# A change to a kernel

A Trainium2 kernel in raw Bass. Each change is traced through the code before it is run; then its result is given, and at the end why.

## The inputs

The reference program's inputs, by name, type and shape:

~~~text
x: float32 [1, 48, 128, 128]
L0_conv_qkv_w: float32 [144, 48]
L0_conv_dw_w: float32 [144, 1, 3, 3]
L0_conv_proj_w: float32 [48, 48]
L0_conv_temperature: float32 [1, 1, 1]
L1_conv_w_in: float32 [288, 48]
L1_conv_w_dw: float32 [288, 1, 3, 3]
L1_conv_fft_mask: float32 [288, 1, 1, 8, 5]
L1_conv_w_out: float32 [48, 144]
L2_conv_A_log: float32 [192, 192]
L2_conv_D_param: float32 [192]
L2_conv_W_B: float32 [192, 192]
L2_conv_b_B: float32 [192]
L2_conv_W_C: float32 [192, 192]
L2_conv_b_C: float32 [192]
L2_conv_W_dt: float32 [192, 192]
L2_conv_b_dt: float32 [192]
L3_conv_w1_off: float32 [48, 48, 3, 3]
L3_conv_b1_off: float32 [48]
L3_conv_w2_off: float32 [4, 48, 1, 1]
L3_conv_b2_off: float32 [4]
L3_conv_w1_mod: float32 [48, 48, 3, 3]
L3_conv_b1_mod: float32 [48]
L3_conv_w2_mod: float32 [48, 48, 1, 1]
L3_conv_b2_mod: float32 [48]
~~~

## The kernel

This version passes the check below. Parts that the changes do not touch are left out, as marked.

~~~python
import numpy as np
from contextlib import ExitStack
import concourse.bass as bass
from concourse import mybir
F32 = mybir.dt.float32
BF16 = mybir.dt.bfloat16
F16 = mybir.dt.float16
I32 = mybir.dt.int32
U32 = mybir.dt.uint32
ALU = mybir.AluOpType
ACT = mybir.ActivationFunctionType
AX = mybir.AxisListType
ds = bass.ds
# ... lines 14 to 21 left out
BLK = 512
P = 128
# ... lines 24 to 26 left out
    def sb(self, name, shape, dt=F32):
        return self.ctx.enter_context(self.nc.sbuf_tensor(f"{self.tag}_{name}", shape, dt))
# ... lines 29 to 121 left out
def wait_past(eng, sem, value):
    if not isinstance(value, int) or value > 0:
        eng.wait_ge(sem, value)
# ... lines 125 to 130 left out
        rows = x_split[0:SPAN, ds((row0 + dy) * W, 4 * W)].rearrange("c (r w) -> c r w", w=W)
        o0, o1 = max(0, -dx), W - max(0, dx)
        for half in range(2):
# ... lines 134 to 145 left out
QUADS = KQUARTER // KT
UNITS = 2 * QUADS
# ... lines 148 to 165 left out
        ln = Names(nc, layer, "a")
# ... lines 167 to 194 left out
        scale = n.sb("scale", [P, 2 * C + 8])
# ... lines 196 to 199 left out
        loaded, proj_loaded, cleared, padded, prepared = (n.sem(s) for s in (
            "loaded", "proj_loaded", "cleared", "padded", "prepared"))
# ... lines 202 to 356 left out
    for k, (half, dy, dx, source) in enumerate(steps):
# ... lines 358 to 363 left out
def project_qkv(nc, image, norm, out_w, halves, values, x_split, x_pair, qk_split, v_split, ones, most):
    with ExitStack() as ctx:
# ... lines 366 to 369 left out
        unit = n.sb("unit", [SPAN, BLK])
# ... lines 371 to 378 left out
        cleared, x_high, lowered_dve, lowered_act, x_low = (n.sem(s) for s in (
            "cleared", "x_high", "lowered_dve", "lowered_act", "x_low"))
        qk_conv, v_conv, squared, norms, rooted, inverse, unit_ready, hi_ready, lo_ready = (n.sem(s) for s in (
            "qk_conv", "v_conv", "squared", "norms", "rooted", "inverse", "unit_ready", "hi_ready", "lo_ready"))
# ... lines 383 to 514 left out
        def _(act):
            def split_high(k):
                nc.scalar.activation(x_split[LO, QUARTERS[k]], image[HI, QUARTERS[k]], ACT.Identity, bias=shift,
                                     scale=rstd).then_inc(x_high, 1)
            def lower(k):
                nc.scalar.activation(image[LO, QUARTERS[k]], image[HI, QUARTERS[k]], ACT.Identity, bias=shift,
                                     scale=rstd).then_inc(lowered_act, 1)
# ... lines 522 to 550 left out
def attend(nc, image, halves, values, out_scale, bound, temp, stats):
    with ExitStack() as ctx:
# ... lines 553 to 565 left out
        sums = n.ps("sums", [P, 2, BLK])
# ... lines 567 to 628 left out
        def _(pe):
            def score(n):
                b, g, slot = n // QUADS, n % QUADS, n // QUADS % 2
                if g == 0:
                    pe.wait_ge(q_loaded[slot], 128 * (b // 2 + 1))
# ... lines 634 to 645 left out
            def weigh_high(u):
                b, g, slot = u // UNITS, u % UNITS, u // UNITS % 2
# ... lines 648 to 655 left out
            def weigh_low(u):
                g, slot = u % UNITS, u // UNITS % 2
# ... lines 658 to 671 left out
        def _(act):
# ... lines 673 to 679 left out
            for u in range(ALL_UNITS):
                act.wait_ge(scores_ready, u + 1)
                wait_past(act, used, u + 1 - RING)
                nc.scalar.activation(prob[:, u % RING, :], scores[:, u % SLOTS_S, :], ACT.Exp, bias=bound[:, 0:1],
                                     scale=temp[:, 0:1]).then_inc(prob_ready, 1)
# ... lines 685 to 688 left out
        def _(dve):
            def low(u):
# ... lines 691 to 734 left out
PATCH = 8
HALF = PATCH // 2
# ... lines 737 to 740 left out
SLAB = PATCH + 2
# ... lines 742 to 750 left out
def patch_filter_layer(nc, image, gmean, norm, sems, ident, d, stats, kept_image, kept):
    with ExitStack() as ctx:
# ... lines 753 to 776 left out
        loaded, masks_loaded, dwa_loaded, cleared, made = (n.sem(s) for s in (
            "loaded", "masks_loaded", "dwa_loaded", "cleared", "made"))
        staged, turned, turned_copied, spectrum, spectrum_copied, mixed, masked, inverted, placed, halo = (
            n.sem(s) for s in ("staged", "turned", "turned_copied", "spectrum", "spectrum_copied", "mixed", "masked",
# ... lines 781 to 785 left out
        def load_masks(sp):
            for dst, src in ((mask[0:64, :], d["mask"]), (mask[64:P, :], d["mask"]), (mask2[0:64, :], d["mask_mirror"]),
                             (mask2[64:P, :], d["mask_mirror"])):
                sp.dma_start(dst, src).then_inc(masks_loaded, 16)
# ... lines 790 to 804 left out
        def make_diagonals(act):
            act.wait_ge(dwa_loaded, 16)
            for t in range(TAPS):
                nc.scalar.activation(diag[:, t, :], ident[:, :], ACT.Copy, scale=dwa[:, t:t + 1]).then_inc(made, 1)
# ... lines 809 to 836 left out
        def _(pe):
            def depthwise(k, ph, taps):
                for t in taps:
# ... lines 840 to 843 left out
                    for out, row0, nrow in ((ps_d, 0, HALF), (ps_m, HALF, PE_ROWS - HALF)):
                        src = slab_a[:, ph, t // 3 + row0:t // 3 + row0 + nrow, t % 3:t % 3 + W]
# ... lines 846 to 858 left out
            def transform(r, hf, ph, conv, out):
# ... lines 860 to 878 left out
                for t in range(4):
                    wait_past(pe, masked, q * 4 + max(0, t - 1))
                    nc.tensor.matmul(ps_y[:, t % 2, 0:MIX], spec[:, t, :], w_in[:, :], start=True,
                                     stop=True).then_inc(mixed, 1)
                for b, c0 in ((0, 0), (1, P)):
                    use = hf * 3 + b
                    wait_past(pe, placed, q * 3 + b - 1)
                    for t in range(4):
                        if b == 0:
                            pe.wait_ge(masked, q * 4 + t + 1)
# ... lines 889 to 921 left out
        def _(act):
            def stage(r, hf):
                q = r * 2 + hf
                wait_past(act, turned, q)
                src = image[HI, ds(r * (PATCH * W) + W, PATCH * W)].rearrange(
                    "c (y p x) -> c p y x", y=PATCH, x=PATCH)[:, 8 * hf:8 * hf + 8]
                dst = staged_x.rearrange("c (p y x) -> c p y x", y=PATCH, x=PATCH)
                nc.scalar.activation(dst, src, ACT.Identity, bias=norm[HI, 1:2], scale=norm[HI, 0:1]).then_inc(staged, 1)
# ... lines 930 to 940 left out
            def place(r, hf, ph, b):
# ... lines 942 to 945 left out
                if b < 2:
                    slab = (slab_a, slab_b)[b]
                    dst = slab[:, ph, 2:SLAB, columns].rearrange("c y (p x) -> c y p x", x=PATCH)
                    src = ps_i[:, use % 2, :].rearrange("c (p y x) -> c y p x", y=PATCH, x=PATCH)
                else:
                    dst = slab_c[:, ph, 2:HALF + 2, columns].rearrange("c y (p x) -> c y p x", x=PATCH)
                    src = ps_i[0:SPAN, use % 2, 0:BLK // 2].rearrange("c (p y x) -> c y p x", y=HALF, x=PATCH)
                nc.scalar.copy(dst, src).then_inc(placed, 1)
# ... lines 954 to 1023 left out
        def _(dve):
            def tap(sem, acc, slab, w, k, t, ph, row0, nrow):
                if t > 0:
                    dve.wait_ge(sem, k * TAPS + t)
                src = slab[:, ph, row0 + t // 3:row0 + t // 3 + nrow, t % 3:t % 3 + W]
                out = acc[:, ph, 0:nrow, :]
                if t == 0:
                    ins = nc.vector.tensor_scalar(out, src, w[:, t:t + 1], None, ALU.mult)
                else:
                    ins = nc.vector.scalar_tensor_tensor(out=out, in0=src, scalar=w[:, t:t + 1], in1=out,
                                                         op0=ALU.mult, op1=ALU.add)
                ins.then_inc(sem, 1)
# ... lines 1036 to 1067 left out
            def count(j):
                dve.wait_ge(added, j + 2)
                nc.vector.bn_stats(stats[HI, ds(j, 1), :].rearrange("c a b -> c (a b)"),
                                   image[HI, ds(j * BLK + W, BLK)]).then_inc(counted, 1)
            def mix(r, hf):
                q = r * 2 + hf
                for t in range(4):
# ... lines 1075 to 1077 left out
                    nc.vector.tensor_tensor(ym[:, t, :], ps_y[:, t % 2, 0:MIX], mask[:, :], ALU.mult).then_inc(masked, 1)
# ... lines 1079 to 1129 left out
D = C * WIN * WIN
D1 = D - P
NT = H // WIN
L = NT * NT
HALF_D = D // 2
GD = 6
NG = D // GD
CH = 1024
# ... lines 1138 to 1145 stand in the diff
SIGMOID_1 = float(1.0 / (1.0 + np.exp(-1.0)))
def scan_layer(nc, image, gmean, norm, sems, ident, d, stats, kept_image, kept):
    parts = nc.dram_tensor("parts", [D, 2, 3, L], BF16, kind="Internal").ap()
    y_rows = nc.dram_tensor("y_rows", [D, L], F32, kind="Internal").ap()
# ... lines 1150 to 1156 stand in the diff
    return y_rows, skip_rows, kept_image, returned
def project_tokens(nc, image, gmean, norm, sems, d, b_c, parts, skip_rows, kept, stats):
    with ExitStack() as ctx:
        n = Names(nc, ctx, "t")
        w_bc = n.sb("w_bc", [SPAN, WIN, 4, P])
        w_dt = n.sb("w_dt", [SPAN, WIN, D])
        w_u = n.sb("w_u", [SPAN, WIN, D])
        bias_bc = n.sb("bias_bc", [P, 4])
# ... lines 1165 to 1169 left out
        first = n.sb("first", [HALF_D, 2, BLK])
# ... lines 1171 to 1173 left out
        both = n.sb("both", [HALF_D, 2, BLK])
        rest = n.sb("rest", [HALF_D, 2, 2, BLK])
        part = n.sb("part", [HALF_D, 2, 3, 2, BLK], BF16)
        names = ("loaded", "cleared", "paired_dve", "paired_act", "dt_ready", "u_ready", "bc_ready", "bc_copied",
                 "absolute", "exponential", "logarithm", "softened", "positive", "softplus", "delta_u", "skipped",
                 "split", "low_split", "skip_stored", "part_stored0", "part_stored1")
        (loaded, cleared, paired_dve, paired_act, dt_ready, u_ready, bc_ready, bc_copied,
         absolute, exponential, logarithm, softened, positive, softplus, delta_u, skipped,
         split, low_split, skip_stored, part_stored0, part_stored1) = (n.sem(s) for s in names)
        part_stored = [part_stored0, part_stored1]
        nblk = L // BLK
        nload = 9
        def load_weights(sp):
            for dst, src in ((bias_bc[:, :], d["b_bc"]), (bias_dt[:, :], d["b_dt"]), (skip_w[:, :], d["skip"])):
                sp.dma_start(dst, src).then_inc(loaded, 16)
            sp.wait_ge(cleared, 3)
            for dst, src in ((w_bc, d["w_bc"]), (w_dt, d["w_dt"]), (w_u, d["w_pick"])):
                for rows, places in ((LO, slice(0, WIN)), (HI, slice(WIN, 2 * WIN))):
                    sp.dma_start(dst[rows], src[:, places]).then_inc(loaded, 16)
            sp.wait_ge(kept, 16 * 2 * NPR)
            sp.wait_ge(loaded, 16 * nload)
# ... lines 1195 to 1203 stand in the diff
            pool.wait_ge(cleared, 7)
        group_norm(nc, "gn2", image, gmean, norm, sems, False, beside_sync=load_weights, beside_pool=clear,
                   stats_ready=stats)
        ps_b = n.ps("ps_b", [P, 4, BLK])
        ps_dt = n.ps("ps_dt", [HALF_D, 2, BLK])
        ps_u = n.ps("ps_u", [HALF_D, 2, BLK])
        block = ctx.enter_context(nc.Block())
# ... lines 1211 to 1214 left out
        def _(sp):
            def tokens(i):
                for half in range(2):
                    rows = slice(half * HALF_D, (half + 1) * HALF_D)
                    sp.wait_ge(skipped, i * 2 + half + 1)
                    sp.nop(nofuse=True)
                    sp.dma_start(skip_rows[rows, ds(i * BLK, BLK)], skip[:, :]).then_inc(skip_stored, 16)
                    for k in range(3):
                        if k < 2:
                            sp.wait_ge(split, i * 6 + half * 3 + (1, 3)[k])
# ... lines 1225 to 1227 left out
                        sp.dma_start(parts[rows, :, k, ds(i * BLK, BLK)], part[:, half, k, :, :]).then_inc(
# ... lines 1229 to 1235 left out
        def _(pool):
            def low_parts(i):
                for half in range(2):
                    nlow = i * 4 + half * 2
                    pool.wait_ge(split, i * 6 + half * 3 + 3)
# ... lines 1241 to 1248 left out
        def _(pe):
            def project(out, w, i):
                for b in range(WIN):
                    rows = image[0:SPAN, ds(i * (16 * W) + W, 16 * W)].rearrange(
# ... lines 1253 to 1256 left out
            def deltas(i, first=False):
                for half in range(2):
# ... lines 1259 to 1261 left out
                    f = slice(half * HALF_D, (half + 1) * HALF_D)
                    project(ps_dt[:, half, :], lambda b: w_dt[:, b, f], i).then_inc(dt_ready, 1)
            def inputs(i, first=False):
                for half in range(2):
                    if not first:
                        pe.wait_ge(skipped, (i - 1) * 2 + half + 1)
                    pe.nop(nofuse=True)
                    f = slice(half * HALF_D, (half + 1) * HALF_D)
                    project(ps_u[:, half, :], lambda b: w_u[:, b, f], i).then_inc(u_ready, 1)
# ... lines 1271 to 1277 stand in the diff
            pe.wait_ge(paired_act, 1)
            deltas(0, True)
            stats(0, True)
            pe.wait_ge(paired_dve, 5)
            pe.wait_ge(paired_act, 3)
            deltas(1)
            inputs(0, True)
# ... lines 1285 to 1291 left out
        def _(act):
            def first_absolute(i):
                act.wait_ge(dt_ready, i * 2 + 2)
                wait_past(act, softened, i * 2)
                for half in range(2):
                    nc.scalar.activation(first[:, half, :], ps_dt[:, half, :], ACT.Abs,
                                         bias=bias_dt[:, half:half + 1]).then_inc(absolute, 1)
            def second_absolute(j):
                act.wait_ge(softened, j * 2 + 2)
                wait_past(act, softplus, j * 2)
                for half in range(2):
                    nc.scalar.activation(second[:, half, :], once[:, half, :], ACT.Abs,
                                         bias=bias_two[:, half:half + 1]).then_inc(absolute, 1)
            def exponentials(i, levels):
                for level, t in levels:
                    act.wait_ge(absolute, i * 4 + level * 2 + 2)
                    nc.scalar.activation(t[:, :, :], t[:, :, :], ACT.Exp, scale=-1.0).then_inc(exponential, 1)
            def logarithms(i, levels):
                for level, t in levels:
                    act.wait_ge(exponential, i * 2 + level + 1)
                    nc.scalar.activation(t[:, :, :], t[:, :, :], ACT.Ln, bias=1.0).then_inc(logarithm, 1)
            def copy_stats(i, ks):
# ... lines 1314 to 1326 stand in the diff
                first_absolute(i)
                exponentials(i, levels)
                copy_stats(i, (0, 1))
                logarithms(i, levels)
                copy_stats(i, (2, 3))
            act.sem_inc(absolute, 2)
            act.sem_inc(exponential, 1)
            act.sem_inc(logarithm, 1)
            for k in (0, 2, 3):
                nc.scalar.activation(rows_of(HI, k, 1), rows_of(HI, k, 1), ACT.Identity, bias=norm[HI, 1:2],
                                     scale=norm[HI, 0:1]).then_inc(paired_act, 1)
# ... lines 1338 to 1349 left out
        def _(dve):
# ... lines 1351 to 1363 left out
            def finish(j):
                for half in range(2):
# ... lines 1366 to 1369 left out
                    wait_past(dve, split, nsplit)
# ... lines 1371 to 1376 left out
                    nc.vector.tensor_scalar(skip[:, :], ps_u[:, half, :], skip_w[:, half:half + 1], SIGMOID_1,
# ... lines 1378 to 1380 left out
                    nc.vector.tensor_copy(part[:, half, 0, :, :], both[:, :, :]).then_inc(split, 1)
                    dve.wait_ge(split, nsplit + 1)
                    wait_past(dve, low_split, j * 4 + half * 2 - 2)
                    nc.vector.tensor_tensor(rest[:, half, :, :], both[:, :, :], part[:, half, 0, :, :],
                                            ALU.subtract).then_inc(split, 1)
                    dve.wait_ge(split, nsplit + 2)
                    nc.vector.tensor_copy(part[:, half, 1, :, :], rest[:, half, :, :]).then_inc(split, 1)
# ... lines 1388 to 1391 left out
            for k, part_k, a in ((1, LO, 0), (1, HI, 1), (2, LO, 0), (3, LO, 0)):
                pair(part_k, k, a)
# ... lines 1394 to 1400 left out
                finish(i - 1)
                rectify(i)
            finish(nblk - 1)
def scan(nc, image, d, b_c, parts, y_rows, kept_image, returned):
    with ExitStack() as ctx:
        n = Names(nc, ctx, "h")
# ... lines 1407 to 1421 stand in the diff
        y = n.ps("y", [P, BLK])
        picked = n.ps("picked", [P, BLK])
        loaded, decayed, negated = n.sem("loaded"), n.sem("decayed"), n.sem("negated")
        y_stored = [n.sem("y_stored0"), n.sem("y_stored1")]
        rows_loaded = [n.sem("rows_loaded0"), n.sem("rows_loaded1")]
        names = ("delta_ready", "du_ready", "du_copied", "keep_ready", "drive_ready", "state_ready", "unit_ready",
                 "extracted", "selected", "y_copied")
        (delta_ready, du_ready, du_copied, keep_ready, drive_ready, state_ready, unit_ready, extracted, selected,
         y_copied) = (n.sem(s) for s in names)
        with nc.Block() as block:
            @block.sync
            def _(sp):
                for dst, src in ((decay[:, :], d["a_log"]), (spread_f, d["spread"]), (diagonal[:, :], d["diagonal"]),
                                 (pick[:, :], d["pick"])):
                    sp.dma_start(dst, src).then_inc(loaded, 16)
                sp.wait_ge(loaded, 64)
            @block.scalar
# ... lines 1439 to 1442 left out
            def _(dve):
# ... lines 1444 to 1446 left out
                nc.vector.memset(picked[:, :], 0.0).then_inc(negated, 1)
# ... lines 1448 to 1454 left out
        halves = [slice(h * BLK, (h + 1) * BLK) for h in range(CH // BLK)]
        @block.sync
        def _(sp):
            def load(g, c):
                wait_past(sp, delta_ready, g * STEPS + SLOTS * (c - 1))
                wait_past(sp, du_ready, g * STEPS + SLOTS * (c - 1))
                sp.nop(nofuse=True)
                src = parts[ds(g * GD, GD), :, :, c * CH:(c + 1) * CH].rearrange("f a p l -> (f a p) l")
                sp.dma_start(rows[0:ROWS_G, c % 2, :], src).then_inc(rows_loaded[c % 2], 16)
# ... lines 1464 to 1474 stand in the diff
                        load(g, c)
                    if c >= 2:
                        for half in range(2):
                            store(g, c - 2, half)
                    elif not first:
                        for half in range(2):
                            store(g - 1, NCH + c - 2, half)
            load(0, 0)
            load(0, 1)
            group(0, first=True)
            with sp.Fori(1, NG) as g:
                group(g)
            for c in range(NCH - 2, NCH):
# ... lines 1488 to 1494 stand in the diff
                s, c, slot = g * STEPS + k, k // SLOTS % NCH, k % SLOTS
                if slot == 0:
                    pe.wait_ge(rows_loaded[c % 2], (g * (NCH // 2) + k // SLOTS // 2 + 1) * 16)
                wait_past(pe, state_ready, s - 1)
                for cols in halves:
                    last = nc.tensor.matmul(keep[:, k % 2, cols], spread[:, 0, slot, :], rows[:, c % 2, cols],
                                            start=True, stop=True)
                last.then_inc(delta_ready, 1)
            def delta_u(g, k):
                s, c, slot = g * STEPS + k, k // SLOTS % NCH, k % SLOTS
                if slot == 0:
                    pe.wait_ge(rows_loaded[c % 2], (g * (NCH // 2) + k // SLOTS // 2 + 1) * 16)
                wait_past(pe, du_copied, s)
                for cols in halves:
                    last = nc.tensor.matmul(du[:, cols], spread[:, 1, slot, :], rows[:, c % 2, cols],
# ... lines 1510 to 1545 stand in the diff
                for k in range(STEPS):
                    if not last or k + 2 < STEPS:
                        delta_u(g, k + 2)
                    if not last or k + 1 < STEPS:
                        delta(g, k + 1)
                    slot_steps(g, k // SLOTS, k % SLOTS, first)
            delta_u(0, 0)
            delta(0, 0)
            delta_u(0, 1)
            for g in range(NG):
                group(g, first=g == 0, last=g == NG - 1)
            for k in range(SLOTS):
                slot_steps(NG, 0, k)
        @block.scalar
        def _(act):
            def copy_du(g, k):
                s = g * STEPS + k
                act.wait_ge(du_ready, s + 1)
                wait_past(act, drive_ready, s - 2)
                nc.scalar.copy(du_sb[k % 3], du[:, :]).then_inc(du_copied, 1)
            def exponential(g, k):
                s = g * STEPS + k
                act.wait_ge(delta_ready, s + 1)
                nc.scalar.activation(keep[:, k % 2, :], keep[:, k % 2, :], ACT.Exp,
# ... lines 1570 to 1578 stand in the diff
                        copy_du(g, k + 2)
                    if not last or k + 1 < STEPS:
                        exponential(g, k + 1)
                    c, slot = k // SLOTS, k % SLOTS
                    if slot in (5, 8) and not (first and c == 0):
                        gy, cy = (g, c - 1) if c else (g - 1, NCH - 1)
                        copy_y(gy, cy, (slot - 5) // 3)
# ... lines 1586 to 1588 left out
            for g in range(NG):
                group(g, first=g == 0, last=g == NG - 1)
            act.wait_ge(state_ready, NG * STEPS)
            act.wait_ge(unit_ready, (NG * NCH - 1) * UNITS_Y)
            for k in range(2):
                px = slice(k * NPIX // 4, (k + 1) * NPIX // 4)
                act.dma_start(image[HI, W + px.start:W + px.stop], kept_image[:, px]).then_inc(returned[k], 16)
            for half in range(2):
                copy_y(NG - 1, NCH - 1, half)
        @block.vector
        def _(dve):
            def recur(g, k):
                s, c, slot = g * STEPS + k, k // SLOTS, k % SLOTS
                if slot == 0:
                    wait_past(dve, unit_ready, (g * NCH + c - 1) * UNITS_Y)
                dve.wait_ge(drive_ready, s + 1)
                dve.wait_ge(keep_ready, s + 1)
                initial = 0.0 if c == 0 else state[1 - c % 2][:, slot, CH - 1:CH]
                nc.vector.tensor_tensor_scan(out=state[c % 2][:, slot, :], data0=keep[:, k % 2, :],
# ... lines 1608 to 1624 stand in the diff
                    recur(g, k)
            for g in range(NG):
                group(g, first=g == 0)
            for slot in range(SLOTS):
                slot_extract(NG, 0, slot)
        @block.gpsimd
        def _(pool):
            def group(g):
                for k in range(STEPS):
                    s, c, slot = g * STEPS + k, k // SLOTS, k % SLOTS
                    pool.wait_ge(du_copied, s + 1)
                    wait_past(pool, state_ready, s - 2)
                    b = b_c[0 if slot < GD else 1]
                    nc.gpsimd.tensor_tensor(drive[k % 3], du_sb[k % 3], b[:, c * CH:(c + 1) * CH],
                                            ALU.mult).then_inc(drive_ready, 1)
            for g in range(NG):
# ... lines 1641 to 1662 left out
NTILE, PER = L // P, 4
NSUM = NTILE // PER
def box_layer(nc, image, gmean, norm, sems, ident, d, stats, out, y_rows, skip_rows, kept_image, returned):
    cells = nc.dram_tensor("cells", [NPIX, PAIR_ROW], F32, kind="Internal").ap()
    with ExitStack() as ctx:
# ... lines 1668 to 1674 left out
        b1 = n.sb("b1", [SPAN, 1])
# ... lines 1676 to 1682 left out
        columns, running, down = table_part[:, 0], table_part[:, 1], table_part[:, 2:4]
# ... lines 1684 to 1697 left out
        (cleared, loaded, absolute, made, summed, weights_made, rows_scaled, weights_split) = (n.sem(name) for name in (
            "cleared", "loaded", "absolute", "made", "summed", "weights_made", "rows_scaled", "weights_split"))
# ... lines 1700 to 1708 left out
        weighed, reduced, divided, turned, added, stored = (n.sem(name) for name in (
            "weighed", "reduced", "divided", "turned", "added", "stored"))
        pads = (slice(0, W), slice((1 + H) * W, (2 + H) * W))
        with ExitStack() as joining, nc.Block() as block:
# ... lines 1713 to 1726 left out
            def _(sp):
# ... lines 1728 to 1734 left out
                for dst, src in ((w1[:, :, LO], d["w1_off"]), (w1[:, :, HI], d["w1_mod"]), (b1[LO, :], d["b1_off"]),
# ... lines 1736 to 1739 left out
                    sp.dma_start(dst, src).then_inc(loaded, 16)
# ... lines 1741 to 1745 left out
            def _(pool):
# ... lines 1747 to 1752 left out
                def make(ins):
                    ins.then_inc(made, 1)
# ... lines 1755 to 1783 left out
            def _(pe):
                for k in range(NTILE):
# ... lines 1786 to 1790 left out
                    for place in range(4):
                        src = y_in[:, g % 2, k % PER, :].rearrange("p (c q) -> p q c", q=4)[:, place]
# ... lines 1793 to 1801 left out
            def _(dve):
# ... lines 1803 to 1808 left out
                for k in range(NTILE):
# ... lines 1810 to 1812 left out
                    for a in range(WIN):
                        px = image[HI, W + k * 4 * W:W + (k + 1) * 4 * W].rearrange(
                            "c (y a x b) -> c a y x b", a=WIN, b=WIN, x=NT)[:, a]
                        src = turned_y[:, k % 4, 2 * a:2 * a + 2, :].rearrange("c b (y x) -> c y x b", x=NT)
                        nc.vector.tensor_tensor(px, src, px, ALU.add).then_inc(y_added, 1)
# ... lines 1818 to 1830 left out
        def split_weights(pool):
            inv = row_scale[:, SPAN:2 * SPAN]
            nc.gpsimd.tensor_tensor(w1, w1, inv.unsqueeze(1).broadcast_to([C, 9, SPAN]), ALU.mult).then_inc(weights_made, 1)
# ... lines 1834 to 1848 left out
        def _(sp):
# ... lines 1850 to 1854 left out
            for i in range(NGROUP):
                sp.wait_ge(added, i + 1)
                sp.dma_start(out[:, i * BLK:(i + 1) * BLK], image[HI, i * BLK + W:(i + 1) * BLK + W]).then_inc(stored, 16)
            sp.wait_ge(stored, 16 * NGROUP)
# ... lines 1859 to 1943 left out
        def _(act):
            def split_high(k):
                nc.scalar.activation(x_split[LO, quarters[k]], image[HI, quarters[k]], ACT.Identity, bias=norm[HI, 1:2],
                                     scale=norm[HI, 0:1]).then_inc(x_high, 1)
            def lower(k):
                nc.scalar.activation(image[LO, quarters[k]], image[HI, quarters[k]], ACT.Identity, bias=norm[HI, 1:2],
                                     scale=norm[HI, 0:1]).then_inc(lower_act, 1)
            def activate(i):
                act.wait_ge(convolved, i + 1)
                wait_past(act, headed, i - 1)
                nc.scalar.activation(act1[:, i % 2, :], ps_c[:, i % 2, :], ACT.Gelu, bias=b1[:, 0:1],
                                     scale=back[:, 0:1]).then_inc(activated, 1)
# ... lines 1956 to 1969 left out
            for split in w_split:
                nc.scalar.copy(split[HI, :, :], split[LO, :, :]).then_inc(weights_split, 1)
# ... lines 1972 to 1994 left out
        def _(dve):
# ... lines 1996 to 2025 left out
            def row(y):
# ... lines 2027 to 2029 left out
                nc.vector.tensor_tensor(prod[:, :, :], got[:, s, :].rearrange("p (k c) -> p k c", c=C),
                                        weight[:, y, :].unsqueeze(2).broadcast_to([P, 16, C]), ALU.mult).then_inc(weighed, 1)
# ... lines 2032 to 2088 left out
class Boxes:
# ... lines 2090 to 2102 left out
        self.part = n.sb("x_part", [P, r, 2, 2, 2])
        self.area = n.sb("x_area", [P, H])
    def then(self, ins):
        self.count += 1
        ins.then_inc(self.step, 1)
# ... lines 2108 to 2112 left out
        rows = slice(y0, y1)
# ... lines 2114 to 2139 left out
    def weights(self, y0, y1):
        nc, then, r = self.nc, self.then, y1 - y0
        edge, pos, cell, fraction, part, size = (self.edge[:, 0:r], self.pos[:, 0:r], self.cell[:, 0:r], self.above[:, 0:r],
                                                 self.part[:, 0:r], self.size[:, 0:r])
        rows = slice(y0, y1)
# ... lines 2145 to 2152 left out
        for ey in range(2):
            for dy in range(2):
                dst = self.weight[:, rows, 8 * ey:8 * ey + 8].rearrange("p y (e b s) -> p y e b s", b=2, s=2)
# ... lines 2156 to 2161 left out
    def scales(self, p):
        rows = slice(p * PIECE_Y, (p + 1) * PIECE_Y)
# ... lines 2164 to 2166 left out
        self.then(tt(scales, scales, self.area[:, rows].unsqueeze(2).broadcast_to([P, PIECE_Y, C]), ALU.mult))
        self.then(self.nc.vector.reciprocal(scales, scales))
def real_fourier(m=PATCH):
    half = m // 2
# ... lines 2171 to 2173 left out
    y, x = np.meshgrid(np.arange(m), np.arange(m), indexing="ij")
    rows, freqs = [], []
    for ky, kx in pairs:
        a = 2 * np.pi * (ky * y + kx * x) / m
        rows += [np.cos(a).ravel() * np.sqrt(2) / m, np.sin(a).ravel() * np.sqrt(2) / m]
        freqs += [(ky, kx)] * 2
    for ky, kx in alone:
        rows.append(np.cos(2 * np.pi * (ky * y + kx * x) / m).ravel() / m)
        freqs.append((ky, kx))
    return np.array(rows), freqs
def constants():
    basis, _ = real_fourier()
    two = np.zeros((P, P))
    two[0:64, 0:64] = two[64:P, 64:P] = basis
    pixel = (np.arange(W, dtype=np.float32) + np.float32(0.5)) / np.float32(W) * np.float32(2) - np.float32(1)
    group = np.zeros((SPAN, SPAN), np.float32)
    group[64:, 64:] = np.kron(np.eye(C // 3), np.full((3, 3), 1 / 3))
    spread = np.zeros((GD, 2, 3, 2, SLOTS, P), np.float32)
    for f in range(GD):
        low, columns = (f, slice(0, HALF_K)) if f < GD // 2 else (f - GD // 2, slice(HALF_K, P))
        for kind in range(2):
            spread[f, kind, :, kind, f, :] = 1
            spread[f, kind, :, kind, GD + low, columns] = 1
# ... lines 2197 to 2203 stand in the diff
            pick[c, place, c, place] = 1
    pick = pick.reshape(C, 4, D)
    return {
        "gmean": group,
        "ident": np.eye(P, dtype=np.float32),
# ... lines 2209 to 2215 stand in the diff
        "fourier_fwd": np.ascontiguousarray(two.T).astype(np.float32),
    }
def mix_order(a, axis):
    a = np.moveaxis(a, axis, -1)
    out = np.zeros(a.shape[:-1] + (MIX,), a.dtype)
    out[..., 0:P] = a[..., 0:P]
    out[..., P:2 * P] = a[..., HID:HID + P]
# ... lines 2223 to 2225 left out
def host_layout(i):
    f = np.ascontiguousarray
# ... lines 2228 to 2232 left out
    def tiles(w):
        return np.stack([w[..., 0:P], np.concatenate([w[..., P:D]] * 2, -1)], -2)
    a = i["L2_conv_A_log"]
    first = a[:, 0:P].reshape(NG, GD, P)
    last = a[:, P:D].reshape(NG, 2, GD // 2, D1).transpose(0, 2, 1, 3).reshape(NG, GD // 2, P)
    a_log = np.concatenate([first, last], 1).reshape(NG * SLOTS, P).T
# ... lines 2239 to 2288 left out
        rows = scan_layer(nc, image, gmean, norm, sems, ident, d, stats, kept_image, kept)
# ... lines 2290 to 2301 left out
~~~

## The check

Each version is built for the chip and then run in the instruction-level simulator with its race detector on. The run must end, and the outputs must be finite and agree with the reference within bounds. A version can fail by a data race, a semaphore race, a deadlock, NaN or inf, wrong values, a read of memory that it has not written, or a refusal by the build. The simulator fills memory that was never written with NaN and refuses most reads of bytes that still belong to an earlier tile.

## Change 1, to the kernel above

~~~diff
--- before.py
+++ after.py
@@ -1138,8 +1138,12 @@
 NCH = L // CH
 SLOTS = GD + GD // 2
 STEPS = SLOTS * NCH
-TB = 32
+TB = 16
 UNIT = GD * TB
+HALF_UNITS = 4
+PAIRS = BLK // (2 * TB)
+PADDED = PAIRS * 3 * TB
+SECTIONS = BLK // (HALF_UNITS * TB)
 UNITS_Y = CH // P
 ROWS_G = GD * 2 * 3
 HALF_K = P // 2
@@ -1150,7 +1154,7 @@
     skip_rows = nc.dram_tensor("skip_rows", [D, L], F32, kind="Internal").ap()
     with ExitStack() as layer:
         ln = Names(nc, layer, "s")
-        b_c = [ln.sb(name, [P, L]) for name in ("b0", "b1", "c0", "c_even", "c_odd")]
+        b_c = [ln.sb(name, [P, L]) for name in ("b0", "b1")] + [ln.sb(name, [P, L // BLK, PADDED]) for name in ("c0", "c1")]
         project_tokens(nc, image, gmean, norm, sems, d, b_c, parts, skip_rows, kept, stats)
         returned = [ln.sem(f"returned{k}") for k in range(4)]
         scan(nc, image, d, b_c, parts, y_rows, kept_image, returned)
@@ -1195,9 +1199,10 @@
         def clear(pool):
             for t in (w_bc[:, :, :, :], w_dt[:, :, :], w_u[:, :, :]):
                 nc.gpsimd.memset(t, 0.0).then_inc(cleared, 1)
-            for k, t in enumerate((b_c[3][HALF_K:P, :], b_c[4][0:HALF_K, :])):
+            for k, t in enumerate((b_c[2], b_c[3])):
                 pool.wait_ge(cleared, 3 + k)
-                nc.gpsimd.memset(t, 0.0).then_inc(cleared, 1)
+                gaps = t[:, :, :].rearrange("p h (j e t) -> p (h j) e t", e=3, t=TB)[:, :, 1, :]
+                nc.gpsimd.memset(gaps, 0.0).then_inc(cleared, 1)
             pool.wait_ge(loaded, 16 * nload)
             nc.gpsimd.tensor_scalar(bias_neg[:, :], bias_dt[:, :], -1.0, None, ALU.mult).then_inc(cleared, 1)
             nc.gpsimd.tensor_scalar(bias_two[:, :], bias_dt[:, :], 2.0, None, ALU.mult).then_inc(cleared, 1)
@@ -1271,7 +1276,7 @@
             def stats(i, first=False):
                 for k in range(4):
                     if not first:
-                        pe.wait_ge(bc_copied, (i - 1) * 5 + (1, 2, 3, 5)[k])
+                        pe.wait_ge(bc_copied, (i - 1) * 4 + k + 1)
                     pe.nop(nofuse=True)
                     project(ps_b[:, k, :], lambda b: w_bc[:, b, k, :], i).then_inc(bc_ready, 1)
             pe.wait_ge(paired_dve, 1)
@@ -1314,13 +1319,13 @@
                 for k in ks:
                     act.wait_ge(bc_ready, i * 4 + k + 1)
                     act.nop(nofuse=True)
-                    if k < 3:
-                        nc.scalar.activation(b_c[k][:, ds(i * BLK, BLK)], ps_b[:, k, :], ACT.Identity,
-                                             bias=bias_bc[:, k:k + 1]).then_inc(bc_copied, 1)
+                    dst, src = b_c[k], ps_b[:, k, :]
+                    if k < 2:
+                        dst = dst[:, ds(i * BLK, BLK)]
                     else:
-                        for to, part_k in ((3, slice(0, HALF_K)), (4, slice(HALF_K, P))):
-                            nc.scalar.activation(b_c[to][part_k, ds(i * BLK, BLK)], ps_b[part_k, k, :], ACT.Identity,
-                                                 bias=bias_bc[part_k, k:k + 1]).then_inc(bc_copied, 1)
+                        dst = dst[:, ds(i, 1), :].rearrange("p h (j e t) -> p (h j) e t", e=3, t=TB)[:, :, 0:3:2, :]
+                        src = src.rearrange("p (e j t) -> p j e t", e=2, t=TB)
+                    nc.scalar.activation(dst, src, ACT.Identity, bias=bias_bc[:, k:k + 1]).then_inc(bc_copied, 1)
             levels = ((0, second), (1, first))
             def step(i):
                 second_absolute(i - 1)
@@ -1407,15 +1412,15 @@
         decay = n.sb("decay", [P, NG * SLOTS])
         spread = n.sb("spread", [P, 2, SLOTS, P], BF16)
         diagonal = n.sb("diagonal", [P, TB])
-        pick = n.sb("pick", [P, 4])
+        pick = n.sb("pick", [P, SECTIONS])
         rows = n.sb("rows", [P, 2, CH], BF16)
         state_odd = n.sb("state_odd", [P, SLOTS, CH])
-        y_sb = n.sb("y_sb", [P, 2, UNIT])
+        y_sb = n.sb("y_sb", [P, HALF_UNITS * UNIT])
         room = [image[:, W + k * CH:W + (k + 1) * CH] for k in range(NPIX // CH)]
         state_even = image[:, W:W + SLOTS * CH].rearrange("p (s t) -> p s t", t=CH)
         state = [state_even, state_odd[:, :, :]]
         drive, du_sb = room[SLOTS:SLOTS + 3], room[SLOTS + 3:SLOTS + 6]
-        masked = [room[SLOTS + 6][:, k * 2 * UNIT:(k + 1) * 2 * UNIT] for k in range(2)]
+        masked = [room[SLOTS + 6][:, k * HALF_UNITS * UNIT:(k + 1) * HALF_UNITS * UNIT] for k in range(2)]
         spread_f = state_odd[0:ROWS_G, 0:2 * SLOTS * P // CH + 1, :].rearrange("p s t -> p (s t)")[:, 0:2 * SLOTS * P]
         keep = n.ps("keep", [P, 2, CH])
         du = n.ps("du", [P, CH])
@@ -1464,11 +1469,10 @@
             def store(g, c, half):
                 sp.wait_ge(y_copied, (g * NCH + c) * 2 + half + 1)
                 sp.nop(nofuse=True)
-                for q in range(4):
-                    t0 = c * CH + half * BLK + q * P
-                    dst = y_rows[ds(g * GD, GD), t0:t0 + P].rearrange("f (b t) -> b f t", t=TB)
-                    sp.dma_start(dst, y_sb[32 * q:32 * q + 4, half, :].rearrange(
-                        "b (f t) -> b f t", t=TB)).then_inc(y_stored[half], 16)
+                t0, run = c * CH + half * BLK, HALF_UNITS * TB
+                dst = y_rows[ds(g * GD, GD), t0:t0 + BLK].rearrange("f (r x) -> r f x", x=run)
+                src = y_sb[32 * half:32 * half + SECTIONS, :].rearrange("r (f x) -> r f x", x=run)
+                sp.dma_start(dst, src).then_inc(y_stored[half], 16)
             def group(g, first=False):
                 for c in range(NCH):
                     if not (first and c < 2):
@@ -1488,7 +1492,7 @@
                 for half in range(2):
                     store(NG - 1, c, half)
             for stored in y_stored:
-                sp.wait_ge(stored, NG * NCH * 64)
+                sp.wait_ge(stored, NG * NCH * 16)
         @block.tensor
         def _(pe):
             def delta(g, k):
@@ -1510,36 +1514,35 @@
                                             start=True, stop=True)
                 last.then_inc(du_ready, 1)
             def unit(g, c, q):
-                h = state[c % 2]
-                w = (g * NCH + c) * UNITS_Y + q
+                h, half, u = state[c % 2], q // HALF_UNITS, q % HALF_UNITS
                 if q == 0:
                     pe.wait_ge(state_ready, (g * NCH + c + 1) * SLOTS)
-                if q % 2 == 0:
-                    wait_past(pe, extracted, (g * NCH + c) * (UNITS_Y // 2) + q // 2)
+                if u == 0:
+                    wait_past(pe, extracted, (g * NCH + c) * 2 + half)
+                low, high = slice(0, HALF_K), slice(HALF_K, P)
                 half_d = GD // 2
-                for stat, d0, d1, s0 in ((2, 0, GD, 0), (3, 0, half_d, GD), (4, half_d, GD, GD)):
-                    for tb in range(4):
-                        t0 = q * P + tb * TB
-                        part = slice(tb * TB, (tb + 1) * TB)
-                        out = y[part, (q % 2) * UNIT + d0 * TB:(q % 2) * UNIT + d1 * TB].rearrange("p (f t) -> p f t", t=TB)
-                        last = nc.tensor.matmul(out, b_c[stat][:, c * CH + t0:c * CH + t0 + TB],
-                                                h[:, s0:s0 + d1 - d0, t0:t0 + TB], start=stat == 2, stop=stat == 4)
+                for stat, k, d0, d1, s0 in ((2, slice(0, P), 0, GD, 0), (3, low, 0, half_d, GD), (3, high, half_d, GD, GD)):
+                    for e in range(2):
+                        for tb in range(4):
+                            t0 = half * BLK + (e * 4 + tb) * HALF_UNITS * TB + u * TB
+                            col = (tb * HALF_UNITS + u) * 3 * TB + e * TB
+                            out = y[tb * 2 * TB:(tb + 1) * 2 * TB, u * UNIT + d0 * TB:u * UNIT + d1 * TB].rearrange(
+                                "p (f t) -> p f t", t=TB)
+                            last = nc.tensor.matmul(out, b_c[stat][k, c * 2 + half, col:col + 2 * TB],
+                                                    h[k, s0:s0 + d1 - d0, t0:t0 + TB],
+                                                    start=stat == 2 and e == 0, stop=stat == 3 and e == 1)
                 last.then_inc(unit_ready, 1)
             def select(g, c, i):
-                e = (g * NCH + c) * (UNITS_Y // 2) + i
+                e = (g * NCH + c) * 2 + i
                 pe.wait_ge(extracted, e + 1)
-                if i % 2 == 0:
-                    wait_past(pe, y_copied, (g * NCH + c) * 2 + i // 2)
-                for j in range(2):
-                    q = (2 * i + j) % 4
-                    last = nc.tensor.matmul(picked[32 * q:32 * q + 4, 0:UNIT], pick[:, :],
-                                            masked[i % 2][:, j * UNIT:(j + 1) * UNIT], start=True, stop=True)
-                last.then_inc(selected, 1)
+                wait_past(pe, y_copied, e - 1)
+                nc.tensor.matmul(picked[32 * i:32 * i + SECTIONS, 0:HALF_UNITS * UNIT], pick[:, :], masked[i],
+                                 start=True, stop=True).then_inc(selected, 1)
             def slot_steps(g, c, k, first=False):
                 if not (first and c == 0):
                     gy, cy = (g, c - 1) if c else (g - 1, NCH - 1)
-                    if k % 2 == 0 and k >= 2:
-                        select(gy, cy, k // 2 - 1)
+                    if k % HALF_UNITS == 0 and k:
+                        select(gy, cy, k // HALF_UNITS - 1)
                     if k < UNITS_Y:
                         unit(gy, cy, k)
             def group(g, first=False, last=False):
@@ -1570,9 +1573,12 @@
                                      scale=decay[:, ds(g * SLOTS + k // STEPS * SLOTS + k % SLOTS, 1)]).then_inc(keep_ready, 1)
             def copy_y(g, c, half):
                 m = (g * NCH + c) * 2 + half
-                act.wait_ge(selected, 2 * m + 2)
-                wait_past(act, y_stored[half], (g * NCH + c) * 64)
-                nc.scalar.activation(y_sb[:, half, :], picked[:, 0:UNIT], ACT.Copy, scale=SIGMOID_1).then_inc(y_copied, 1)
+                act.wait_ge(selected, m + 1)
+                wait_past(act, y_stored[half], (g * NCH + c) * 16)
+                rows = slice(32 * half, 32 * half + SECTIONS)
+                nc.scalar.activation(y_sb[rows, :].rearrange("r (f u t) -> r u f t", u=HALF_UNITS, t=TB),
+                                     picked[rows, 0:HALF_UNITS * UNIT].rearrange("r (u f t) -> r u f t", f=GD, t=TB),
+                                     ACT.Copy, scale=SIGMOID_1).then_inc(y_copied, 1)
             def group(g, first=False, last=False):
                 for k in range(STEPS):
                     if not last or k + 2 < STEPS:
@@ -1608,17 +1614,18 @@
                                              data1=drive[k % 3], initial=initial, op0=ALU.mult,
                                              op1=ALU.add).then_inc(state_ready, 1)
             def extract(g, c, i):
-                e = (g * NCH + c) * (UNITS_Y // 2) + i
-                dve.wait_ge(unit_ready, (g * NCH + c) * UNITS_Y + 2 * i + 2)
+                e = (g * NCH + c) * 2 + i
+                dve.wait_ge(unit_ready, (g * NCH + c) * UNITS_Y + (i + 1) * HALF_UNITS)
                 wait_past(dve, selected, e - 1)
                 split = "p (f t) -> p f t"
-                nc.vector.tensor_tensor(masked[i % 2].rearrange(split, t=TB), y[:, 0:2 * UNIT].rearrange(split, t=TB),
-                                        diagonal[:, :].unsqueeze(1).broadcast_to([P, 2 * GD, TB]),
+                nc.vector.tensor_tensor(masked[i].rearrange(split, t=TB),
+                                        y[:, 0:HALF_UNITS * UNIT].rearrange(split, t=TB),
+                                        diagonal[:, :].unsqueeze(1).broadcast_to([P, HALF_UNITS * GD, TB]),
                                         ALU.mult).then_inc(extracted, 1)
             def slot_extract(g, c, slot, first=False):
-                if slot % 2 == 0 and slot >= 2 and not (first and c == 0):
+                if slot % HALF_UNITS == 0 and slot and not (first and c == 0):
                     gy, cy = (g, c - 1) if c else (g - 1, NCH - 1)
-                    extract(gy, cy, slot // 2 - 1)
+                    extract(gy, cy, slot // HALF_UNITS - 1)
             def group(g, first=False):
                 for k in range(STEPS):
                     slot_extract(g, k // SLOTS, k % SLOTS, first)
@@ -2197,7 +2204,8 @@
     spread = spread.reshape(ROWS_G, 2 * SLOTS * P)
     place_in_block = np.arange(P)
     diagonal = (place_in_block[:, None] % TB == np.arange(TB)[None, :]).astype(np.float32)
-    block_of = (place_in_block[:, None] // TB == np.arange(4)[None, :]).astype(np.float32)
+    section = place_in_block // TB % 2 * 4 + place_in_block // (2 * TB)
+    section_of = (section[:, None] == np.arange(SECTIONS)[None, :]).astype(np.float32)
     pick = np.zeros((C, 4, C, 4), np.float32)
     for c in range(C):
         for place in range(4):
@@ -2209,7 +2217,7 @@
         "fourier_inv": (two / 2).astype(np.float32),
         "spread": spread,
         "diagonal": diagonal,
-        "pick": block_of,
+        "pick": section_of,
         "w_pick": pick,
         "triangle": np.ascontiguousarray(np.stack([np.triu(np.ones((P, P), np.float32), -k) for k in range(2)], 1)),
         "centre": np.ascontiguousarray(np.stack(np.broadcast_arrays(pixel[:, None], pixel[None, :]), -1)),
~~~

### Trace

1. Hunks in order.
   - Constants: `TB` 32→16, so `UNIT`=96; new `HALF_UNITS`=4, `PAIRS`=16, `PADDED`=768, `SECTIONS`=8.
   - `b_c`: five `[P, L]` buffers become two of those plus `c0`, `c1` of `[P, L // BLK, PADDED]`.
   - `clear`: zeroes gaps instead of half-partitions; semaphore `cleared`.
   - PE `stats` and ACT `copy_stats`: `bc_copied` goes from 5 to 4 per block.
   - `scan` buffers: `pick`, `y_sb`, `masked`.
   - `store`: one DMA instead of four; `y_stored` threshold 64→16.
   - `unit`, `select`, `slot_steps`: PSUM `y` and `picked`; `extracted`, `selected`.
   - `copy_y`, `extract`, `slot_extract`: counts and shapes.
   - Host: `section_of` replaces `block_of`.

2. Sizes. `pick` being `(C, 4, C, 4)` reshaped to `(C, 4, D)` gives D=4C, so WIN=2. The layout suggests L=4096, D=192, NG=32, NCH=4; the argument needs only the ratios. Old `b_c`: 5·4096·4 = 81920 bytes. New: 2·16384 + 2·(8·768·4=24576) = 81920 bytes. `y_sb` was 2·192 and is now 4·96 words, both 1536 bytes. `pick` grows by 16 bytes and `diagonal` shrinks by 64. `masked` is 2·384 = 768 columns, as before, inside its room of 1024. Space does not grow.

3. Gaps in `c0`, `c1`. `"p h (j e t) -> p (h j) e t"` has j stride 48 and h stride 768 = 16·48, so the merge is exact. `[:, :, 1, :]` is 16 columns at offset 16 of every 48. `copy_stats` writes `0:3:2`, offsets 0 and 32. Together all 48 are written on all 128 partitions, so no column of a pair stays NaN. `cleared` runs 3, 4, 5, then the two bias operations reach 7, which `pool.wait_ge(cleared, 7)` expects.

4. `copy_stats` shapes. Destination `[P,16,2,16]`, source `ps_b` `"p (e j t) -> p j e t"` also `[P,16,2,16]`. Token e·256+j·16+t lands at j·48+e·32+t. Three free dimensions on ScalarE also occur in `stage`, and the PSUM side is a 4-byte read. For i=1, `stats` waits 1,2,3,4 on `bc_copied`, and ACT copies k=0..3 in that order for i=0. Bank k is free when overwritten. Any wait on this semaphore in the omitted tail lines cannot be checked.

5. `unit` arithmetic. Take half=1, u=2, tb=3, e=1: `t0` = 512+7·64+32 = 992; `col` = 14·48+16 = 688. In block `c*2+1`, pair j=14, columns 16..47 are the gap then e=1 tokens. Those tokens are 256+14·16 = 480 within the block; 512+480 = 992 agrees. For e=0 the slice is tokens then gap. So the two e passes fill rows 0..15 and 16..31 of the quadrant and add zero to the other. The last column is 15·48+48 = 768, within bounds.

6. Are the state rows right for stat 3? `low` uses features 0..2, `high` features 3..5, each from slots 6..8. `spread` places feature f<3 in columns 0:64 and f−3 in 64:128. The old `c_odd` read the upper 64 rows of the same projection, so `c1` holds usable values there. K=64 at start partition 0 or 64, with output at 32·tb, are legal tile positions according to the Trainium skill's TensorE page.

7. Written bits. Each quadrant's first matmul (stat 2, e=0) has `start`; M=32 fills exactly that quadrant. The Trainium skill's PSUM page says clearing is per bank × written quadrants, so tb=1 does not clear tb=0. Unit u+1 clears the bits of unit u only after unit u has finished its sums; data stays. Every column 0..96 of the unit is set by stat 2 before stat 3 adds.

8. Could the low and high matmuls collide? They are different row tiles, (0, 32tb) and (64, 32tb), writing the same bank and quadrant with no wait between. The same PSUM page states that row tiles of one mode writing one bank × quadrant at once raise an error on silicon. Columns differ (0..47 against 48..95), which does not help on the chip. In low e=1, tb=0 is followed by only three matmuls before high e=0, tb=0. This is a real chip hazard. The check is a simulator with a race detector; both writes are on one queue, touch disjoint bytes, and MATMULs start and complete in program order. Nothing printed shows the detector treating one engine's writes as concurrent. It stays open as the main risk.

9. `extract`. `y[:, 0:384]`, `masked[i]` and the broadcast `diagonal` are all `[P,24,16]`. It waits for 4 or 8 units of the chunk. `masked[i]` is reused two extracts later and `wait_past(dve, selected, e - 1)` covers select e−2. `unit` with u=0 waits until every earlier extract is done, so `y` is never rewritten under DVE.

10. `select` and `copy_y`. Row p maps to section (p//16%2)·4+p//32 = e·4+tb, and section r covers tokens r·64, matching `t0`. Output is `[8,384]` at partition 32·i. `copy_y` reorders (u f t) to (f u t), so the row holds f·64+u·16+t. `store` sends x=64 per (r,f) to `"f (r x) -> r f x"`; the token order is right.

11. Does relaxing to `y_copied >= e - 1` race? Select e writes quadrant `i`; copy e−1 reads the other quadrant of that bank, so bytes are disjoint and the PSUM page allows different quadrants. In steady state, PE at k=8 first issues `delta(g, 9)`, needing recur 7, hence exponential 7, which ACT issued after the slot-5 copy. In the tail that chain is missing, but four units lie between. Copy e−2, the same quadrant, is closed by the wait.

12. Semaphores and storage. `selected` rises once per half, so `m + 1` is exact. Each half has one store of 16, and `copy_y` waits (g·NCH+c)·16 before rewriting its rows, so only one DMA per semaphore is in flight. Final `NG * NCH * 16` matches.

13. Deadlock. DVE slot 4 needs units 0..3, issued by PE at slots 0..3. PE slot 4 first needs recur 3, which DVE issues before that extract. DVE slot 8 needs units 4..7; PE slot 8 needs recur 7, issued earlier. ACT slots 5 and 8 wait on selects at PE slots 4 and 8, and the exponentials DVE needs (up to 7) are issued by ACT iteration 6. The tail runs slots 0..8 on PE and DVE, so both selects happen. No cycle appears.

14. Weighing: values, counts, bounds and space all trace through. The riskiest new access is the zero-padded stationary slice; the `gaps` memset closes it. The remaining doubts are the row tiles sharing a bank quadrant and, less so, the quadrant overlap in `picked`. The forecast is a pass, with a data race through a PSUM bank conflict as the likeliest alternative.

Verdict before the run: it passes the check (chance of passing: 77 in 100).

### Result

The version failed with a data race.

~~~text
PsumBankConflict: PSUM bank conflict (core 0): PE WRITE(h_y) and the earlier PE WRITE(h_y) both use PSUM bank 6, partitions 0-31, and nothing orders them: the earlier instruction is PE instruction #35329 and engine PE is only synchronized with PE instructions through #35310. PSUM collision: two Tensor Engine matmuls from different row tiles (stationary operands at SBUF partitions 0 and 64, tiling mode 64x32) write the same PSUM bank quadrant (partitions 0-31 and 0-31) without ordering. The PE array runs different row tiles of one tiling mode concurrently; on trn2 this is NRT error 1004 (PSUM_COLLISION) at 4 or more fp32 columns per matmul and silently wrong sums at 1-2 columns.
Prior Instruction I-57288 :  PE Matmult out=[dt.float32@h_y_set:[[512, 32], [1, 48]]] in=[dt.float32@k_image_set+6528:[[17408, 64], [1024, 3], [1, 16]], dt.float32@s_c1_set+16:[[6144, 64], [1, 32]]] start_tensor_calc=False stop_tensor_calc=True tile_size=(64, 32) tile_position=(0, 0) 
Current Instruction I-57292 :  PE Matmult out=[dt.float32@h_y_set+48:[[512, 32], [1, 48]]] in=[dt.float32@k_image_set+1120384:[[17408, 64], [1024, 3], [1, 16]], dt.float32@s_c1_set+393216:[[6144, 64], [1, 32]]] start_tensor_calc=False stop_tensor_calc=False tile_size=(64, 32) tile_position=(64, 0) 
~~~

## Trying a fix

Step 8 found it: I-57288 is `low` with e=1, tb=0 at tile_position (64-row mode) (0, 0), I-57292 is `high` with e=0, tb=0 at (64, 0), both in `h_y`, bank 6. A completion wait must separate `low` from `high`, also across units; no PSUM bank is spare.

~~~diff
--- before.py
+++ after.py
@@ -1428,4 +1428,5 @@
         picked = n.ps("picked", [P, BLK])
         loaded, decayed, negated = n.sem("loaded"), n.sem("decayed"), n.sem("negated")
+        low_summed = n.sem("low_summed")
         y_stored = [n.sem("y_stored0"), n.sem("y_stored1")]
         rows_loaded = [n.sem("rows_loaded0"), n.sem("rows_loaded1")]
@@ -1516,4 +1517,5 @@
             def unit(g, c, q):
                 h, half, u = state[c % 2], q // HALF_UNITS, q % HALF_UNITS
+                w = (g * NCH + c) * UNITS_Y + q
                 if q == 0:
                     pe.wait_ge(state_ready, (g * NCH + c + 1) * SLOTS)
@@ -1523,4 +1525,8 @@
                 half_d = GD // 2
                 for stat, k, d0, d1, s0 in ((2, slice(0, P), 0, GD, 0), (3, low, 0, half_d, GD), (3, high, half_d, GD, GD)):
+                    if k == low:
+                        wait_past(pe, unit_ready, w)
+                    elif k == high:
+                        pe.wait_ge(low_summed, w + 1)
                     for e in range(2):
                         for tb in range(4):
@@ -1532,4 +1538,6 @@
                                                     h[k, s0:s0 + d1 - d0, t0:t0 + TB],
                                                     start=stat == 2 and e == 0, stop=stat == 3 and e == 1)
+                    if k == low:
+                        last.then_inc(low_summed, 1)
                 last.then_inc(unit_ready, 1)
             def select(g, c, i):
~~~

The last `low` matmul raises `low_summed` once per unit, and matmuls complete in order, so `high` starts after all eight `low` writes. The wait for `unit_ready` at `w` keeps the previous unit's `high` ahead of the next `low`. Both counts come from PE instructions already issued, so no deadlock arises. One semaphore is added and no memory. The run stopped in the first unit, so `extract`, `select`, `copy_y` and `store` remain unproved; their arithmetic holds. Chance of passing: 83 in 100.

The patched version stopped with an error in the simulator.

~~~text
RuntimeError: I-57293: start=False matmul into h_y outside an open accumulation group in that PSUM bank (none started, already stopped, or the data belongs to another group): missing start=True?
~~~

### A second try, on top of the first

The row-tile conflict of the first try no longer shows; a second fault behind it now does. The message refuses I-57293, a `start=False` matmul into `h_y`. The added wait likely moved the numbering by one, so this is the former I-57292: `high`, e=0, tb=0. In each quadrant the group opens at stat 2, e=0. The change wrote `stop=stat == 3 and e == 1`, but stat 3 now names two passes, so `low` with e=1 already stops the group; the first conflict message printed I-57288 with `stop_tensor_calc=True`. `high` then adds to a closed group. Before the change `stop=stat == 4` marked only the last of three passes. A repair has to leave the stop to `high`, e=1, alone; a fresh start in `high` would open a second group and clear bits.

~~~diff
--- before.py
+++ after.py
@@ -1537,5 +1537,5 @@
                             last = nc.tensor.matmul(out, b_c[stat][k, c * 2 + half, col:col + 2 * TB],
                                                     h[k, s0:s0 + d1 - d0, t0:t0 + TB],
-                                                    start=stat == 2 and e == 0, stop=stat == 3 and e == 1)
+                                                    start=stat == 2 and e == 0, stop=k == high and e == 1)
                     if k == low:
                         last.then_inc(low_summed, 1)
~~~

Each quadrant now sees one start at stat 2, e=0, four additions without a stop, and one stop at `high`, e=1, the pattern of the version before the change. The next unit's start then follows a closed group, and `extract` waits for `unit_ready`, raised after the last stop. The waits and counts of the first try stay. Everything after the first unit is still unrun, chiefly the reordered copy and the single store. Chance of passing: 85 in 100.

The patched version passed the check.

The pass confirms that the waits on `low_summed` and `unit_ready`, together with the single stop, satisfy the check; the patched version was not run on a chip. The fault is cured and the halved `TB` stays. What is given up is the overlap of `low` and `high` row tiles within a unit. No run that got past the first unit left out the `unit_ready` wait, so no run shows its need.

## Why change 1 failed

The deciding rule is on the PSUM page that step 8 cites: software must order row tiles that share a bank. Before the change, full-height operands with zero-filled halves (`c_even`, `c_odd`) gave one row tile.

The second rule is the simulator's: these `start=False` matmuls are accepted only while the group is open on their quadrant, so the last product on each quadrant alone may stop it. On trn2 that page measures no effect of `last_mm`, so the moved stop serves the check, while the wait on `low_summed` is what removes the hazard on a chip.

A chip is at risk from the first fault: these matmuls exceed that page's threshold for error 1004 (not run on a chip).

The trace in hindsight. Step 8 found the right pair, counted the three matmuls between correctly and called it a real chip hazard. Then, while leaving it open as the main risk, it discounted it for the check with "both writes are on one queue, touch disjoint bytes, and MATMULs start and complete in program order".

Neither ground closes it. Ordered starts and ends do not exclude overlap: the Trainium skill's TensorE page has matmuls in different row tiles starting about 4 ns apart and running concurrently. Disjoint columns do not help either, since the PSUM page guards by bank and quadrant. The assumption left unchecked was that the race detector ignores two writes from one engine, although step 14 itself names a data race through a PSUM bank conflict as the likeliest alternative.

Step 7 followed the starts and the written bits of each quadrant but not the stops. Listing `stop=stat == 3 and e == 1` beside the two `stat` 3 passes would have shown the second fault before any run.

Step 14 then weighed a named rule violation as a doubt. It also called the zero-padded stationary slice the riskiest new access, although step 8 had named the row tiles as the main risk. The other doubt, in step 11, stands unchanged in the patched version, which keeps `wait_past(pe, y_copied, e - 1)` and passes the check.

To carry over. When a change splits a matmul's contraction rows so that stationary operands start at different SBUF partitions, check whether those row tiles, of one tiling mode, write the same PSUM bank and quadrant. If so, require a wait on the earlier matmul's completion or an explicit drain between them, or give them one row tile or different banks, because PE queue order and disjoint columns do not separate them. Then list the start and stop of every pass, and let only the last one on each bank and quadrant stop the group.
